# Dense-adjacency graph attention layer with layer normalization and a residual

A Trainium2 kernel in raw Bass, and a series of changes to it. Each change is traced through the code, then its result is given.

The kernel normalizes the rows of `x`, projects them into `haug`, and then takes one of two branches by the value `flag`: a fast masked aggregation or a general softmax. The slices fix H = 4, F = 128, HD = 32 and HA = 33, and the 4096 floats of `d_rows` equal `N // 2`, so N = 8192, NT = 64, BLOCKS = 16 and CHUNKS = 32. On the fast branch TensorE turns adjacency tiles in PSUM banks 6 and 7 and accumulates masked products in banks 0 to 5, while VectorE and ScalarE build the masks. In block b the two engines' `flush(b)` copies the accumulators of block b - 1 into views of `hbig`; `flush(0)` copies freshly cleared ones. GpSimd's `combine(b)` and `finish(b)` turn block b's copies into output rows, and counting semaphores such as `masks_used`, `acc_copied` and `acc_read` order the engines.

## The inputs

The reference program's inputs, by name, type and shape:

~~~text
x: float32 [8192, 128]
adj: float32 [8192, 8192]
L0_gnn_W: float32 [128, 128]
L0_gnn_a: float32 [64, 1]
L0_gnn_gamma: float32 [128]
L0_gnn_beta: float32 [128]
~~~

## The kernel

This version passes the check below.

~~~python
import math
import concourse.bass as bass
from concourse import mybir
from contextlib import ExitStack
RMAX = bass.bass_isa.ReduceOp.max
def kernel_body(nc, x, adj, W, a, gamma, beta, out):
    fp32 = mybir.dt.float32
    bf16 = mybir.dt.bfloat16
    fp16 = mybir.dt.float16
    ALU = mybir.AluOpType
    ACT = mybir.ActivationFunctionType
    AX = mybir.AxisListType
    P = 128
    N, F = x.shape
    HD = a.shape[0] // 2
    H = W.shape[1] // HD
    HA = HD + 1
    NT = N // P
    EPS = 1e-5
    SLOPE = 0.2
    RANGE = 14.0
    H_LOW, H_HIGH = 2.0 ** -3, 2.0 ** 5
    PG = 8
    PSTEPS = NT // PG
    SG = 16
    SSTEPS = NT // SG
    IB = 4
    BI = IB * P
    BLOCKS = N // BI
    CJ = 2
    LJ = 4
    NBUF = 4
    CPL = LJ // CJ
    CHUNKS = NT // CJ
    LOADS = NT // LJ
    WC = 4 * HA
    LO = 2048.0
    SCALE = 21 * math.log(2.0)
    DEEP = 4
    STATS_AT = 8
    ZH = H - 1
    ctx = ExitStack()
    with ctx:
        def sb(name, shape, dt):
            return ctx.enter_context(nc.sbuf_tensor(name, shape, dt))
        def sem(name):
            return ctx.enter_context(nc.semaphore(name))
        weights = sb("weights", [P, NT, H, WC], fp16)
        adj_in = sb("adj_in", [P, NBUF, IB, LJ * P], fp32)
        maskA = sb("maskA", [P, DEEP, CJ, BI], fp16)
        maskB = sb("maskB", [P, 2, H, CJ, BI], fp16)
        below = sb("below", [P, DEEP, ZH, CJ, BI], bf16)
        s_rows = sb("s_rows", [P, 2, H, BI], fp32)
        hbig = sb("hbig", [P, NT * H * HA], fp32)
        haug = hbig[:, :].rearrange("p (t h c) -> p t h c", h=H, c=HA)
        sd = sb("sd", [P, 2 * H, NT], fp32)
        negd = sb("negd", [P, NT, H], fp32)
        coefs = sb("coefs", [P, NT, H, 2], fp32)
        expU = sb("expU", [P, NT, H], fp32)
        expV = sb("expV", [P, NT, H], fp32)
        ident = sb("ident", [P, P], fp32)
        ident16 = sb("ident16", [P, P], bf16)
        ones = sb("ones", [P, P], fp32)
        zero16 = sb("zero16", [1, 512], fp16)
        gam = sb("gam", [P, F], fp32)
        bet = sb("bet", [P, F], fp32)
        small = sb("small", [P, 64], fp32)
        hsum = sb("hsum", [P, H * HA], fp32)
        zf = below[:, :, :, :, :].bitcast(fp32).rearrange("p a b c d -> p (a b c d)")
        bf = maskB[:, :, :, :, :].bitcast(fp32).rearrange("p a b c d -> p (a b c d)")
        wf = weights[:, :, :, :].bitcast(fp32).rearrange("p a b c -> p (a b c)")
        xin = wf[:, 0:NT * F].rearrange("p (t f) -> p t f", f=F)
        hn = wf[:, NT * F:2 * NT * F].rearrange("p (t f) -> p t f", f=F)
        place = [0]
        def take(n):
            place[0] += n
            assert place[0] <= zf.shape[1]
            return zf[:, place[0] - n:place[0]]
        hnT = take(2 * PG * P).rearrange("p (s t n) -> p s t n", s=2, n=P)
        Wsb = take(F)
        WT = take(F)
        WA = take(2 * H)
        Asd = take(2 * H)
        stats = take(NT * 6).rearrange("p (t c) -> p t c", c=6)
        mv = take(NT * 2).rearrange("p (t c) -> p t c", c=2)
        rstd = take(NT)
        nmr = take(NT)
        vpe = take(NT)
        epsc = sb("epsc", [P, SG], fp32)[:, :]
        mhalf = sb("mhalf", [P, SG], fp32)[:, :]
        mone = sb("mone", [P, IB * H], fp32)[:, :]
        WG = 4
        WSTEPS = NT // WG
        XN = WG * H * HA
        XW = 4
        xw = [bf[:, k * XN:(k + 1) * XN].rearrange("p (t h c) -> p t h c", h=H, c=HA) for k in range(XW)]
        sd_st = bf[:, XW * XN:XW * XN + 4 * P].rearrange("p (k n) -> p k n", n=P)
        o = XW * XN + 4 * P
        yv = bf[:, o:o + 2 * NT * H].rearrange("p (k h t) -> p k h t", h=H, k=2)
        o += 2 * NT * H
        hmax = bf[:, o:o + PSTEPS]
        LN_FLOATS = 4 * IB * F + 10 * IB
        def ln_buffers(region, at):
            def rows(k, n=1):
                return region[:, at + k * IB * F:at + (k + n) * IB * F]
            st = at + 4 * IB * F
            return {
                "feat": rows(0).rearrange("p (i f) -> p i f", f=F),
                "yout": rows(1).rearrange("p (i f) -> p i f", f=F),
                "x_res": rows(2, 2).rearrange("p (s i f) -> p s i f", s=2, f=F),
                "stats": region[:, st:st + 6 * IB].rearrange("p (i c) -> p i c", c=6),
                "mv": region[:, st + 6 * IB:st + 8 * IB].rearrange("p (i c) -> p i c", c=2),
                "lnst": region[:, st + 8 * IB:st + 10 * IB].rearrange("p (k i) -> p k i", i=IB),
            }
        e = 0
        sums = hbig[:, 0:IB * H * 2 * HA].rearrange("p (i h k c) -> p i h k c", h=H, k=2, c=HA)
        e += IB * H * 2 * HA
        uu = hbig[:, e:e + IB * H * HA].rearrange("p (i h c) -> p i h c", h=H, c=HA)
        e += IB * H * HA
        vv = hbig[:, e:e + IB * H * HA].rearrange("p (i h c) -> p i h c", h=H, c=HA)
        e += IB * H * HA
        ln_fast = ln_buffers(hbig[:, :], e)
        e += LN_FLOATS
        feat, x_res = ln_fast["feat"], ln_fast["x_res"]
        e0 = hbig[:, e:e + IB * H].rearrange("p (i h) -> p i h", h=H)
        e += IB * H
        assert e <= NT * H * HA
        logits = wf[:, 0:N]
        probs = wf[:, N:2 * N]
        cap = adj_in[:, :, :, :].rearrange("p a b c -> p (a b c)")[:, 0:N]
        d_rows = s_rows[:, :, :, :].rearrange("p a b c -> p (a b c)")
        DC = N // 2
        ln_gen = ln_buffers(bf, 0)
        probsT = maskA[:, :, :, :].bitcast(fp32).rearrange("p s u i -> p s (u i)")
        TG = 4
        GROUPS = NT // TG
        neg_max = small[:, 38:39]
        denom = small[:, 39:40]
        inv_denom = small[:, 40:41]
        flag = sb("flag", [P, 1], mybir.dt.int32)
        psum = ctx.enter_context(nc.psum_tensor("psum", [P, 8, 512], fp32))
        bank = [psum[:, i] for i in range(8)]
        ptr = [[bank[0], bank[1]], [bank[6], bank[7]]]
        ph = [bank[2], bank[3]]
        psd = bank[4]
        pmisc = bank[5]
        accA = [bank[i][:, 0:3 * WC].rearrange("p (h c) -> p h c", c=WC) for i in range(IB)]
        accB = [bank[4 + i][:, 0:2 * WC].rearrange("p (i c) -> p i c", c=WC) for i in range(IB // 2)]
        turned = [bank[6 + s][:, :].bitcast(bf16).rearrange("p (u i) -> p u i", i=BI) for s in range(2)]
        parts_A = psum[:, 0:IB, 0:3 * WC].rearrange("p i (g z c) -> p i g z c", z=2, c=HA)
        sums_A = sums[:, :, 0:3].rearrange("p i h k c -> p i (h k) c")
        sums_and_parts = [(sums_A, parts_A)]
        for q in range(IB // 2):
            parts_B = psum[:, 4 + q, 0:2 * WC].rearrange("p (i k z c) -> p i k z c", k=2, z=2, c=HA)
            sums_and_parts.append((sums[:, 2 * q:2 * q + 2, 3], parts_B))
        def acc(it, h):
            return accA[it][:, h, :] if h < 3 else accB[it // 2][:, it % 2, :]
        sd_dram = nc.dram_tensor("sd_scratch", [2 * H, N], fp32, kind="Internal").ap()
        consts_loaded = sem("consts_loaded")
        a_loaded = sem("a_loaded")
        consts_made = sem("consts_made")
        asd_clear = sem("asd_clear")
        wt_turned = sem("wt_turned")
        wt_copied = sem("wt_copied")
        wa_made = sem("wa_made")
        wa_copied = sem("wa_copied")
        x_loaded = [sem(f"x_loaded{i}") for i in range(SSTEPS)]
        stats_made = sem("stats_made")
        moments_made = sem("moments_made")
        norm_made = sem("norm_made")
        hn_made = sem("hn_made")
        hn_turned = sem("hn_turned")
        hnT_copied = sem("hnT_copied")
        h_made = sem("h_made")
        h_copied = sem("h_copied")
        hmax_made = sem("hmax_made")
        s_turned = sem("s_turned")
        s_copied = sem("s_copied")
        sd_stored = sem("sd_stored")
        col_max = sem("col_max")
        all_max = sem("all_max")
        bias_made = sem("bias_made")
        exps_made = sem("exps_made")
        expU_negated = sem("expU_negated")
        y_made = sem("y_made")
        coefs_made = sem("coefs_made")
        scaled = sem("scaled")
        hi_made = sem("hi_made")
        lo_made = sem("lo_made")
        hsum_made = sem("hsum_made")
        hsum_copied = sem("hsum_copied")
        adj_loaded = [sem(f"adj_loaded{i}") for i in range(NBUF)]
        rows_loaded = [sem(f"rows_loaded{i}") for i in range(2)]
        x_res_loaded = [sem(f"x_res_loaded{i}") for i in range(2)]
        tile_turned = sem("tile_turned")
        maskA_made = sem("maskA_made")
        below_made = sem("below_made")
        masks_made = sem("masks_made")
        masks_used = sem("masks_used")
        lows_copied = sem("lows_copied")
        acc_copied = sem("acc_copied")
        acc_read = sem("acc_read")
        pool_step = sem("pool_step")
        dve_step = sem("dve_step")
        flag_made = sem("flag_made")
        gen_adj = sem("gen_adj")
        gen_d = sem("gen_d")
        gen_d_used = sem("gen_d_used")
        gen_logits = sem("gen_logits")
        gen_probs = sem("gen_probs")
        gen_turned = sem("gen_turned")
        gen_copied = sem("gen_copied")
        gen_multiplied = sem("gen_multiplied")
        gen_summed = sem("gen_summed")
        gen_feat = sem("gen_feat")
        feat_made = sem("feat_made")
        feat_stats = sem("feat_stats")
        feat_moments = sem("feat_moments")
        y_stored = sem("y_stored")
        block = ctx.enter_context(nc.Block())
        def chain_on(eng, counter):
            count = [0]
            def step(ins):
                count[0] += 1
                ins.then_inc(counter, 1)
                eng.wait_ge(counter, count[0])
            return step
        def fast(eng):
            eng.wait_ge(flag_made, 1)
            return eng.value_load(flag[0:1, 0:1], min_val=0, max_val=1)
        @block.sync
        def _(sp):
            x_v = x.rearrange("(t p) f -> p t f", p=P)
            for g in range(SSTEPS):
                sp.dma_start(xin[:, g * SG:(g + 1) * SG], x_v[:, g * SG:(g + 1) * SG, :]).then_inc(x_loaded[g], 16)
            sp.dma_start(Wsb, W).then_inc(consts_loaded, 16)
            sp.dma_start(gam[:, :], gamma.partition_broadcast(P)).then_inc(consts_loaded, 16)
            sp.dma_start(bet[:, :], beta.partition_broadcast(P)).then_inc(consts_loaded, 16)
            sp.wait_ge(s_copied, 1)
            sp.dma_start(sd_dram.rearrange("(k h) (t p) -> (h t) k p", p=P, k=4), sd_st).then_inc(sd_stored, 16)
            sp.wait_ge(sd_stored, 16)
            adj_v = adj.rearrange("(b i p) j -> b p i j", i=IB, p=P)
            adj_t = adj.rearrange("(t p) j -> t p j", p=P)
            xr_v = x.rearrange("(b i p) f -> b p i f", i=IB, p=P)
            def block_loads(b, half):
                sp.wait_ge(acc_read, b + 1)
                sp.dma_start(s_rows[:, half], sd_dram[0:H, bass.ds(b * BI, BI)].partition_broadcast(P)).then_inc(rows_loaded[half], 16)
                with sp.Fori(0, LOADS // NBUF) as q:
                    for k in range(NBUF):
                        sp.wait_ge(tile_turned, b * CHUNKS + q * (NBUF * CPL) + (k + 1) * CPL)
                        sp.dma_start(adj_in[:, k], adj_v[b][:, :, bass.ds(q * (NBUF * LJ * P) + k * LJ * P, LJ * P)]).then_inc(adj_loaded[k], 16)
                sp.wait_ge(hsum_copied, 1)
                sp.dma_start(x_res[:, half], xr_v[b]).then_inc(x_res_loaded[half], 16)
            def general():
                sp.wait_ge(coefs_made, 1)
                sp.wait_ge(flag_made, 1)
                with sp.Fori(0, BLOCKS) as b:
                    sp.wait_ge(acc_read, b + 2)
                    sp.dma_start(ln_gen["x_res"][:, 0], xr_v[b]).then_inc(x_res_loaded[0], 16)
                    with sp.Fori(0, IB) as i:
                        sp.wait_ge(gen_feat, (b * IB + i) * H + 1)
                        sp.dma_start(cap, adj_t[b * IB + i]).then_inc(gen_adj, 16)
                        with sp.Fori(0, H) as h:
                            for c in range(2):
                                sp.wait_ge(gen_d_used, ((b * IB + i) * H + h) * 2 + (c + 1))
                                sp.dma_start(d_rows, sd_dram[bass.ds(h + H, 1), c * DC:(c + 1) * DC].partition_broadcast(P)).then_inc(gen_d, 16)
            takes = fast(sp)
            with sp.If(takes > 0):
                with sp.Fori(0, BLOCKS // 2) as bp:
                    for half in range(2):
                        block_loads(bp * 2 + half, half)
            with sp.Else():
                general()
        @block.gpsimd
        def _(pool):
            def chain():
                return chain_on(pool, pool_step)
            nc.gpsimd.memset(Asd, 0.0).then_inc(asd_clear, 1)
            nc.gpsimd.memset(ones[:, :], 1.0)
            nc.gpsimd.memset(zero16[:, :], 0.0)
            nc.gpsimd.memset(mhalf, -0.5)
            nc.gpsimd.memset(mone, -1.0)
            nc.gpsimd.memset(epsc, EPS)
            nc.gpsimd.memset(haug[:, :, :, HD:HA], 1.0)
            nc.gpsimd.memset(ident[:, :], 0.0).then_inc(pool_step, 1)
            pool.wait_ge(pool_step, 1)
            nc.gpsimd.affine_select(out=ident[:, :], in_=ident[:, :], compare_op=ALU.not_equal, fill=1.0,
                                    base=0, pattern=[[-1, P]], channel_multiplier=1).then_inc(pool_step, 1)
            pool.wait_ge(pool_step, 2)
            pool.sem_clear(pool_step)
            nc.gpsimd.tensor_copy(ident16[:, :], ident[:, :]).then_inc(consts_made, 1)
            pool.wait_ge(asd_clear, 1)
            a_v = a.rearrange("(k d) o -> k d o", k=2)
            for h in range(H):
                for k in range(2):
                    pool.dma_start(Asd[h * HD:(h + 1) * HD, k * H + h:k * H + h + 1], a_v[k]).then_inc(a_loaded, 16)
            for g in range(SSTEPS):
                ts = slice(g * SG, (g + 1) * SG)
                pool.wait_ge(moments_made, g + 1)
                step = chain()
                step(nc.gpsimd.tensor_tensor(vpe[:, ts], mv[:, ts, 1], epsc, ALU.add))
                step(nc.gpsimd.tensor_tensor(rstd[:, ts], vpe[:, ts], mhalf, ALU.pow))
                step(nc.gpsimd.tensor_tensor(nmr[:, ts], mv[:, ts, 0], rstd[:, ts], ALU.mult))
                pool.sem_clear(pool_step)
                nc.gpsimd.tensor_scalar(nmr[:, ts], nmr[:, ts], -1.0, None, ALU.mult).then_inc(norm_made, 1)
            pool.wait_ge(col_max, 3)
            nc.gpsimd.partition_all_reduce(small[:, 16:16 + 2 * H + 1], small[:, 0:2 * H + 1], P, RMAX).then_inc(all_max, 1)
            pool.wait_ge(consts_loaded, 48)
            pool.sem_inc(acc_read, 2)
            out_v = out.rearrange("(b i p) f -> b p i f", i=IB, p=P)
            def over(ap, n):
                return ap.unsqueeze(len(ap.shape)).broadcast_to(list(ap.shape) + [n])
            def finish(b, half, buf):
                feat, yout, mv, lnst = (buf[k] for k in ("feat", "yout", "mv", "lnst"))
                pool.wait_ge(feat_moments, b + 2)
                step = chain()
                nc.gpsimd.tensor_tensor(feat, feat, over(mv[:, :, 0], F), ALU.subtract)
                step(nc.gpsimd.tensor_tensor(lnst[:, 0], mv[:, :, 1], epsc[:, 0:IB], ALU.add))
                step(nc.gpsimd.tensor_tensor(lnst[:, 1], lnst[:, 0], mhalf[:, 0:IB], ALU.pow))
                step(nc.gpsimd.tensor_tensor(feat, feat, over(lnst[:, 1], F), ALU.mult))
                step(nc.gpsimd.tensor_tensor(feat, feat, gam[:, :].unsqueeze(1).broadcast_to([P, IB, F]), ALU.mult))
                step(nc.gpsimd.tensor_tensor(feat, feat, bet[:, :].unsqueeze(1).broadcast_to([P, IB, F]), ALU.add))
                pool.sem_clear(pool_step)
                nc.gpsimd.tensor_tensor(yout, feat, buf["x_res"][:, half], ALU.add).then_inc(acc_read, 1)
                pool.wait_ge(acc_read, b + 3)
                pool.dma_start(out_v[b], yout).then_inc(y_stored, 16)
                pool.wait_ge(y_stored, b * 16 + 16)
            def combine(b):
                hs_b = hsum[:, :].rearrange("p (h c) -> p h c", c=HA).unsqueeze(1).broadcast_to([P, IB, H, HA])
                pool.wait_ge(acc_copied, b + 2)
                step = chain()
                step(nc.gpsimd.tensor_tensor(sums.rearrange("p i h k c -> p (i h k) c"), sums.rearrange("p i h k c -> p (i h k) c"),
                                             over(coefs[:, bass.ds(b * IB, IB)].rearrange("p i h k -> p (i h k)"), HA), ALU.mult))
                step(nc.gpsimd.tensor_tensor(uu, sums[:, :, :, 0], sums[:, :, :, 1], ALU.add))
                step(nc.gpsimd.tensor_scalar(e0, uu[:, :, :, HD], 0.0, None, ALU.is_equal))
                step(nc.gpsimd.tensor_tensor(vv, hs_b, over(e0, HA), ALU.mult))
                step(nc.gpsimd.tensor_tensor(uu, uu, vv, ALU.add))
                step(nc.gpsimd.tensor_tensor(e0, uu[:, :, :, HD], mone.rearrange("p (i h) -> p i h", h=H), ALU.pow))
                pool.sem_clear(pool_step)
                nc.gpsimd.tensor_tensor(feat.rearrange("p i (h c) -> p i h c", c=HD), uu[:, :, :, 0:HD],
                                        over(e0, HD), ALU.mult).then_inc(feat_made, 1)
            takes = fast(pool)
            with pool.If(takes > 0):
                pool.wait_ge(hsum_copied, 1)
                pool.wait_ge(coefs_made, 1)
                nc.gpsimd.memset(feat, 0.0).then_inc(feat_made, 1)
                with pool.Fori(0, BLOCKS // 2) as bp:
                    for half in range(2):
                        pool.wait_ge(x_res_loaded[half], bp * 16 + 16)
                        combine(bp * 2 + half)
                        finish(bp * 2 + half, half, ln_fast)
            with pool.Else():
                with pool.Fori(0, BLOCKS) as b:
                    pool.wait_ge(x_res_loaded[0], b * 16 + 16)
                    finish(b, 0, ln_gen)
        @block.vector
        def _(dve):
            dve.sem_inc(masks_made, DEEP)
            dve.sem_inc(maskA_made, 1)
            for g in range(SSTEPS):
                dve.wait_ge(x_loaded[g], 16)
                for t in range(g * SG, (g + 1) * SG):
                    last = nc.vector.bn_stats(stats[:, t], xin[:, t])
                last.then_inc(stats_made, 1)
                dve.wait_ge(stats_made, g + 1)
                for t in range(g * SG, (g + 1) * SG):
                    last = nc.vector.bn_aggr(mv[:, t], stats[:, t])
                last.then_inc(moments_made, 1)
            dve.wait_ge(wt_turned, 1)
            nc.vector.tensor_copy(WT, pmisc[:, 0:F]).then_inc(wt_copied, 1)
            dve.wait_ge(wa_made, 1)
            nc.vector.tensor_copy(WA, pmisc[:, F:F + 2 * H]).then_inc(wa_copied, 1)
            def max_h(st):
                dve.wait_ge(h_copied, st + 1)
                nc.vector.tensor_reduce(hmax[:, st:st + 1], haug[:, st * PG:(st + 1) * PG, :, 0:HD], axis=AX.XYZ, op=ALU.max,
                                        apply_absolute_value=True).then_inc(hmax_made, 1)
            LAG = 2
            for st in range(PSTEPS + LAG):
                if st < PSTEPS:
                    dve.wait_ge(hn_turned, st + 1)
                    if st >= 2:
                        dve.wait_ge(h_made, st - 1)
                    for i in range(2):
                        last = nc.vector.tensor_copy(hnT[:, st % 2, 4 * i:4 * i + 4],
                                                     ptr[st % 2][i][:, :].rearrange("p (t n) -> p t n", n=P))
                    last.then_inc(hnT_copied, 1)
                if st >= LAG:
                    max_h(st - LAG)
            dve.wait_ge(h_copied, PSTEPS)
            dve.wait_ge(hmax_made, PSTEPS)
            nc.vector.tensor_reduce(small[:, 0:H], sd[:, H:2 * H, :], axis=AX.X, op=ALU.max).then_inc(col_max, 1)
            nc.vector.tensor_reduce(small[:, H:2 * H], sd[:, H:2 * H, :], axis=AX.X, op=ALU.min, negate=True).then_inc(col_max, 1)
            nc.vector.tensor_reduce(small[:, 2 * H:2 * H + 1], hmax, axis=AX.X, op=ALU.max).then_inc(col_max, 1)
            dve.wait_ge(s_turned, 1)
            nc.vector.tensor_copy(sd_st, pmisc[:, 0:4 * P].rearrange("p (k n) -> p k n", n=P)).then_inc(s_copied, 1)
            nc.vector.tensor_scalar(negd[:, :, :].rearrange("p t h -> p h t"), sd[:, H:2 * H, :], -1.0, None, ALU.mult)
            dve.wait_ge(all_max, 1)
            nc.vector.tensor_scalar(small[:, 56:60], small[:, 16:16 + H], -1.0, SCALE, ALU.mult, ALU.add)
            nc.vector.tensor_scalar(small[:, 60:64], small[:, 16:16 + H], -SLOPE, SCALE, ALU.mult, ALU.add).then_inc(bias_made, 1)
            for h in range(H):
                nc.vector.tensor_scalar(yv[:, 0, h], sd[:, h, :], small[:, 16 + h:17 + h], 0.0, ALU.add, ALU.min)
                last = nc.vector.tensor_scalar(yv[:, 1, h], sd[:, h, :], small[:, 16 + h:17 + h], 0.0, ALU.add, ALU.max)
            last.then_inc(y_made, 1)
            step = chain_on(dve, dve_step)
            nc.vector.tensor_scalar(small[:, 36:37], small[:, 24:25], H_HIGH, None, ALU.is_le)
            nc.vector.tensor_scalar(small[:, 37:38], small[:, 24:25], H_LOW, None, ALU.is_ge)
            step(nc.vector.tensor_tensor(small[:, 32:36], small[:, 16:16 + H], small[:, 16 + H:16 + 2 * H], ALU.add))
            step(nc.vector.tensor_scalar(small[:, 32:36], small[:, 32:36], RANGE, None, ALU.is_le))
            step(nc.vector.tensor_reduce(small[:, 41:42], small[:, 32:38], axis=AX.X, op=ALU.min))
            nc.vector.tensor_copy(flag[:, :], small[:, 41:42]).then_inc(flag_made, 1)
            dve.sem_clear(dve_step)
            def row_stats(buf):
                for i in range(IB):
                    last = nc.vector.bn_stats(buf["stats"][:, i], buf["feat"][:, i])
                last.then_inc(feat_stats, 1)
            def row_moments(buf):
                dve.wait_ge(feat_stats, 1)
                dve.sem_clear(feat_stats)
                for i in range(IB):
                    last = nc.vector.bn_aggr(buf["mv"][:, i], buf["stats"][:, i])
                last.then_inc(feat_moments, 1)
            def general():
                dve.wait_ge(coefs_made, 1)
                dve.wait_ge(sd_stored, 16)
                dve.sem_inc(gen_d_used, 1)
                dve.sem_inc(gen_feat, 1)
                dve.sem_inc(feat_moments, 1)
                BIG = 9e15
                with dve.Fori(0, BLOCKS) as b:
                    with dve.Fori(0, IB) as i:
                        t = b * IB + i
                        dve.wait_ge(acc_read, b + 2)
                        dve.wait_ge(gen_adj, t * 16 + 16)
                        step = chain_on(dve, dve_step)
                        step(nc.vector.tensor_scalar(cap, cap, 0.0, 2 * BIG, ALU.is_gt, ALU.mult))
                        step(nc.vector.tensor_scalar(cap, cap, -BIG, None, ALU.add))
                        dve.sem_clear(dve_step)
                        with dve.Fori(0, H) as h:
                            m = t * H + h
                            step = chain_on(dve, dve_step)
                            for c in range(2):
                                part = logits[:, c * DC:(c + 1) * DC]
                                dve.wait_ge(gen_d, m * 32 + (c + 1) * 16)
                                nc.vector.tensor_scalar(part, d_rows, sd[:, bass.ds(h, 1), bass.ds(t, 1)].squeeze(2), None,
                                                        ALU.add).then_inc(gen_d_used, 1)
                                dve.wait_ge(gen_d_used, m * 2 + (c + 2))
                                step(nc.vector.scalar_tensor_tensor(part, part, SLOPE, part, ALU.mult, ALU.max))
                                step(nc.vector.tensor_tensor(part, part, cap[:, c * DC:(c + 1) * DC], ALU.min))
                            nc.vector.tensor_reduce(neg_max, logits, axis=AX.X, op=ALU.max, negate=True).then_inc(gen_logits, 1)
                            dve.sem_clear(dve_step)
                            for g in range(GROUPS):
                                dve.wait_ge(gen_turned, m * GROUPS + (g + 1))
                                if g >= 2:
                                    dve.wait_ge(gen_multiplied, m * GROUPS + (g - 1))
                                nc.vector.tensor_copy(probsT[:, g % 2], bank[6 + g % 2][:, :]).then_inc(gen_copied, 1)
                            dve.wait_ge(gen_summed, m + 1)
                            step = chain_on(dve, dve_step)
                            step(nc.vector.reciprocal(inv_denom, denom))
                            dve.sem_clear(dve_step)
                            nc.vector.tensor_scalar(ln_gen["feat"][:, bass.ds(i, 1), bass.ds(h * HD, HD)].squeeze(1), bank[0][:, 0:HD],
                                                    inv_denom, None, ALU.mult).then_inc(gen_feat, 1)
                    dve.wait_ge(gen_feat, b * (IB * H) + (IB * H + 1))
                    row_stats(ln_gen)
                    row_moments(ln_gen)
            takes = fast(dve)
            with dve.If(takes > 0):
                dve.wait_ge(exps_made, 1)
                nc.vector.tensor_scalar(expU[:, :, :], expU[:, :, :], -1.0, None, ALU.mult).then_inc(expU_negated, 1)
                dve.wait_ge(expU_negated, 1)
                with dve.Fori(0, WSTEPS // 2) as g2:
                    for q in range(2):
                        g = g2 * 2 + q
                        for k, ex in enumerate((expU, expV)):
                            nc.vector.tensor_tensor(xw[2 * q + k], haug[:, bass.ds(g * WG, WG)],
                                                    ex[:, bass.ds(g * WG, WG), :].unsqueeze(3).broadcast_to([P, WG, H, HA]),
                                                    ALU.mult).then_inc(scaled, 1)
                    for q in range(2):
                        g = g2 * 2 + q
                        for k in range(2):
                            dve.wait_ge(hi_made, g * 2 + (k + 1))
                            nc.vector.scalar_tensor_tensor(weights[:, bass.ds(g * WG, WG), :, (2 * k + 1) * HA:(2 * k + 2) * HA],
                                                           weights[:, bass.ds(g * WG, WG), :, 2 * k * HA:(2 * k + 1) * HA], -LO,
                                                           xw[2 * q + k], ALU.mult, ALU.add).then_inc(lo_made, 1)
                    dve.wait_ge(lo_made, g2 * 4 + 4)
                dve.wait_ge(hsum_made, 1)
                nc.vector.tensor_copy(hsum[:, :], pmisc[:, 0:H * HA]).then_inc(hsum_copied, 1)
                dve.wait_ge(coefs_made, 1)
                dve.wait_ge(sd_stored, 16)
                def edges(c, k):
                    dve.wait_ge(tile_turned, c + (2 * NBUF + 1))
                    dve.wait_ge(masks_used, c + 1)
                    nc.vector.tensor_scalar(maskA[:, k % DEEP], turned[k % 2], 0.0, 1.0, ALU.is_le, ALU.subtract).then_inc(maskA_made, 1)
                def masks(c, k, half, next_edges=True):
                    dve.wait_ge(masks_used, c + (DEEP - 1))
                    dve.wait_ge(maskA_made, c + 2)
                    for u in range(CJ):
                        jt = k * CJ + u
                        nc.vector.scalar_tensor_tensor(maskB[:, k % 2, 0, u], s_rows[:, half, 0], negd[:, jt:jt + 1, 0],
                                                       maskA[:, k % DEEP, u], ALU.is_lt, ALU.logical_and)
                    if next_edges:
                        edges(c + 1, k + 1)
                    dve.wait_ge(below_made, c + 1)
                    nc.vector.tensor_tensor(maskB[:, k % 2, H - ZH:H].rearrange("p h u i -> p h (u i)"),
                                            below[:, k % DEEP].rearrange("p h u i -> p h (u i)"),
                                            maskA[:, k % DEEP].rearrange("p u i -> p (u i)").unsqueeze(1).broadcast_to([P, ZH, CJ * BI]),
                                            ALU.logical_and).then_inc(masks_made, 1)
                def flush(b):
                    dve.wait_ge(lows_copied, b + 1)
                    for dst, src in sums_and_parts:
                        last = nc.vector.tensor_tensor(dst, src[:, :, :, 0], dst, ALU.add)
                    last.then_inc(acc_copied, 1)
                def attend(b, half, loads, last=False):
                    dve.wait_ge(rows_loaded[half], loads)
                    for k in range(CHUNKS):
                        masks(b * CHUNKS + k, k, half, next_edges=not (last and k == CHUNKS - 1))
                        if k == 0:
                            flush(b)
                        if k == STATS_AT:
                            dve.wait_ge(feat_made, b + 1)
                            row_stats(ln_fast)
                        if k == STATS_AT + 1:
                            row_moments(ln_fast)
                edges(0, 0)
                with dve.Fori(0, BLOCKS // 2 - 1) as bp:
                    for half in range(2):
                        attend(bp * 2 + half, half, bp * 16 + 16)
                for half in range(2):
                    attend(BLOCKS - 2 + half, half, 8 * BLOCKS, last=half == 1)
                flush(BLOCKS)
                dve.wait_ge(feat_made, BLOCKS + 1)
                row_stats(ln_fast)
                row_moments(ln_fast)
            with dve.Else():
                general()
        @block.scalar
        def _(act):
            LAG = 2
            for st in range(PSTEPS + LAG):
                if st < PSTEPS:
                    act.wait_ge(norm_made, st * PG // SG + 1)
                    for t in range(st * PG, (st + 1) * PG):
                        last = nc.scalar.activation(hn[:, t], xin[:, t], ACT.Relu, bias=nmr[:, t:t + 1], scale=rstd[:, t:t + 1])
                    last.then_inc(hn_made, 1)
                if st >= LAG:
                    t0 = (st - LAG) * PG
                    act.wait_ge(h_made, st - LAG + 1)
                    for i in range(2):
                        nc.scalar.activation(haug[:, t0 + 4 * i:t0 + 4 * i + 4, :, 0:HD],
                                             ph[i][:, :].rearrange("p (t h c) -> p t h c", h=H, c=HD), ACT.Copy)
                    nc.scalar.activation(sd[:, :, t0:t0 + PG], psd[:, 0:PG * 2 * H].rearrange("p (t c) -> p c t", c=2 * H),
                                         ACT.Copy).then_inc(h_copied, 1)
            act.wait_ge(bias_made, 1)
            for h in range(H):
                nc.scalar.activation(expU[:, :, h], sd[:, H + h, :], ACT.Exp, bias=small[:, 56 + h:57 + h])
                last = nc.scalar.activation(expV[:, :, h], sd[:, H + h, :], ACT.Exp, bias=small[:, 60 + h:61 + h], scale=SLOPE)
            last.then_inc(exps_made, 1)
            act.wait_ge(y_made, 1)
            nc.scalar.activation(coefs[:, :, :, 0].rearrange("p t h -> p h t"), yv[:, 0], ACT.Exp, scale=1.0 - SLOPE)
            nc.scalar.activation(coefs[:, :, :, 1].rearrange("p t h -> p h t"), yv[:, 1], ACT.Exp, scale=SLOPE - 1.0).then_inc(coefs_made, 1)
            def general():
                with act.Fori(0, NT * H) as m:
                    act.wait_ge(gen_logits, m + 1)
                    nc.scalar.activation(probs, logits, ACT.Exp, bias=neg_max, accum_out=denom).then_inc(gen_probs, 1)
            takes = fast(act)
            with act.If(takes > 0):
                with act.Fori(0, WSTEPS // 2) as g2:
                    for q in range(2):
                        for k in range(2):
                            act.wait_ge(scaled, g2 * 4 + (2 * q + k + 1))
                            nc.scalar.activation(weights[:, bass.ds((g2 * 2 + q) * WG, WG), :, 2 * k * HA:(2 * k + 1) * HA],
                                                 xw[2 * q + k], ACT.Copy, scale=1.0 / LO).then_inc(hi_made, 1)
                def flush(b):
                    act.wait_ge(masks_used, b * CHUNKS + DEEP)
                    act.wait_ge(acc_read, b + 1)
                    for dst, src in sums_and_parts:
                        last = nc.scalar.activation(dst, src[:, :, :, 1], ACT.Copy, scale=1.0 / LO)
                    last.then_inc(lows_copied, 1)
                def compare(c, k, half):
                    act.wait_ge(masks_made, c + 1)
                    for u in range(CJ):
                        for z in range(ZH):
                            h = H - ZH + z
                            last = nc.scalar.activation(below[:, k % DEEP, z, u], s_rows[:, half, h], ACT.Relu,
                                                        bias=negd[:, k * CJ + u:k * CJ + u + 1, h], scale=-1.0)
                    last.then_inc(below_made, 1)
                with act.Fori(0, BLOCKS // 2) as bp:
                    for half in range(2):
                        b = bp * 2 + half
                        act.wait_ge(rows_loaded[half], bp * 16 + 16)
                        for k in range(CHUNKS):
                            compare(b * CHUNKS + k, k, half)
                            if k == 1:
                                if half == 0:
                                    act.wait_ge(hsum_copied, 1)
                                flush(b)
                flush(BLOCKS)
            with act.Else():
                general()
        @block.tensor
        def _(pe):
            pe.sem_inc(tile_turned, 2 * NBUF)
            pe.wait_ge(consts_made, 1)
            pe.wait_ge(consts_loaded, 48)
            nc.tensor.transpose(pmisc[:, 0:F], Wsb, ident[:, :]).then_inc(wt_turned, 1)
            pe.wait_ge(wt_copied, 1)
            pe.wait_ge(a_loaded, 16 * 2 * H)
            nc.tensor.matmul(pmisc[:, F:F + 2 * H], WT, Asd, start=True, stop=True).then_inc(wa_made, 1)
            pe.wait_ge(wa_copied, 1)
            def turn_rows(st):
                pe.wait_ge(hn_made, st + 1)
                if st >= 2:
                    pe.wait_ge(hnT_copied, st - 1)
                for t in range(PG):
                    last = nc.tensor.transpose(ptr[st % 2][t // 4][:, (t % 4) * P:(t % 4 + 1) * P], hn[:, st * PG + t], ident[:, :])
                last.then_inc(hn_turned, 1)
            turn_rows(0)
            for st in range(PSTEPS):
                if st + 1 < PSTEPS:
                    turn_rows(st + 1)
                pe.wait_ge(hnT_copied, st + 1)
                if st >= 1:
                    pe.wait_ge(h_copied, st)
                for t in range(PG):
                    nc.tensor.matmul(ph[t // 4][:, (t % 4) * F:(t % 4 + 1) * F], hnT[:, st % 2, t], Wsb, start=True, stop=True)
                    last = nc.tensor.matmul(psd[:, t * 2 * H:(t + 1) * 2 * H], hnT[:, st % 2, t], WA, start=True, stop=True)
                last.then_inc(h_made, 1)
            pe.wait_ge(h_copied, PSTEPS)
            for k in range(4):
                last = nc.tensor.transpose(pmisc[:, k * P:(k + 1) * P], sd[:, 2 * k:2 * k + 2, :].rearrange("p h t -> p (h t)"), ident[:, :])
            last.then_inc(s_turned, 1)
            def general():
                with pe.Fori(0, BLOCKS * IB) as t:
                    with pe.Fori(0, H) as h:
                        m = t * H + h
                        pe.wait_ge(gen_probs, m + 1)
                        def turn_probs(g):
                            if g >= 2:
                                pe.wait_ge(gen_copied, m * GROUPS + (g - 1))
                            for u in range(TG):
                                j = (g * TG + u) * P
                                last = nc.tensor.transpose(bank[6 + g % 2][:, u * P:(u + 1) * P], probs[:, j:j + P], ident[:, :])
                            last.then_inc(gen_turned, 1)
                        turn_probs(0)
                        for g in range(GROUPS):
                            if g + 1 < GROUPS:
                                turn_probs(g + 1)
                            pe.wait_ge(gen_copied, m * GROUPS + (g + 1))
                            for u in range(TG):
                                last = nc.tensor.matmul(bank[0][:, 0:HD], probsT[:, g % 2, u * P:(u + 1) * P],
                                                        haug[:, g * TG + u, bass.ds(h, 1), 0:HD].squeeze(1),
                                                        start=g + u == 0, stop=g * TG + u == NT - 1)
                            last.then_inc(gen_multiplied, 1)
                        pe.drain().then_inc(gen_summed, 1)
            takes = fast(pe)
            with pe.If(takes > 0):
                pe.wait_ge(s_copied, 1)
                for t in range(NT):
                    last = nc.tensor.matmul(pmisc[:, 0:H * HA], ones[:, :], hbig[:, t * H * HA:(t + 1) * H * HA],
                                            start=t == 0, stop=t == NT - 1)
                last.then_inc(hsum_made, 1)
                pe.wait_ge(hsum_copied, 1)
                def turn(slot, k, cc):
                    a16 = adj_in[:, k].bitcast(bf16)
                    for u in range(CJ):
                        for it in range(IB):
                            j0 = 2 * (cc * CJ + u) * P
                            last = nc.tensor.transpose(turned[slot][:, u, it * P:(it + 1) * P],
                                                       a16[:, it, j0 + 1:j0 + 2 * P:2], ident16[:, :])
                    last.then_inc(tile_turned, 1)
                def clear():
                    for i in range(6):
                        last = nc.tensor.matmul(bank[i][:, :], zero16[0:1, 0:P], zero16[0:1, :], start=True, stop=False,
                                                skip_group_check=True)
                    return last
                def products(c, k):
                    pe.wait_ge(masks_made, c + (DEEP + 1))
                    for u in range(CJ):
                        w = weights[:, k * CJ + u]
                        for it in range(IB):
                            cols = slice(it * P, (it + 1) * P)
                            mA = maskA[:, k % DEEP, u, cols]
                            nc.tensor.matmul(accA[it][:, :, 0:2 * HA], mA, w[:, 0:3, 0:2 * HA], start=False, stop=False,
                                             skip_group_check=True)
                            nc.tensor.matmul(accB[it // 2][:, it % 2, 0:2 * HA], mA, w[:, 3, 0:2 * HA], start=False, stop=False,
                                             skip_group_check=True)
                            for h in range(H):
                                last = nc.tensor.matmul(acc(it, h), maskB[:, k % 2, h, u, cols], w[:, h], start=False, stop=False,
                                                        skip_group_check=True)
                    last.then_inc(masks_used, 1)
                def attend(b, last=False):
                    for k in range(CHUNKS):
                        ahead = k + 2
                        load, part = divmod(ahead, CPL)
                        if not (last and ahead >= CHUNKS):
                            if part == 0:
                                pe.wait_ge(adj_loaded[load % NBUF], b * (16 * LOADS // NBUF) + 16 * (load // NBUF + 1))
                            pe.wait_ge(maskA_made, b * CHUNKS + (k + 2))
                            turn(ahead % 2, load % NBUF, part)
                        if k == 0:
                            pe.wait_ge(acc_copied, b + 1)
                            clear()
                        products(b * CHUNKS + k, k)
                clear().then_inc(masks_used, DEEP)
                pe.wait_ge(adj_loaded[0], 16)
                turn(0, 0, 0)
                turn(1, 0, 1)
                with pe.Fori(0, BLOCKS - 1) as b:
                    attend(b)
                attend(BLOCKS - 1, last=True)
            with pe.Else():
                general()
_INS = ["x", "adj", "L0_gnn_W", "L0_gnn_a", "L0_gnn_gamma", "L0_gnn_beta"]
def kernel(**inputs):
    import numpy as _np
    import concourse.bacc as _bacc
    from concourse import mybir as _mybir
    from concourse.bass_utils import run_bass_kernel_spmd as _run
    nc = _bacc.Bacc("TRN2", target_bir_lowering=False, num_devices=1)
    arrays, args = {}, []
    for name in _INS:
        arr = _np.ascontiguousarray(inputs[name])
        arrays[f"in_{name}_dram"] = arr
        args.append(nc.dram_tensor(f"in_{name}_dram", arr.shape, _mybir.dt.from_np(arr.dtype), kind="ExternalInput").ap())
    o = nc.dram_tensor("out_0_dram", arrays["in_x_dram"].shape, _mybir.dt.float32, kind="ExternalOutput").ap()
    kernel_body(nc, *args, o)
    r = _run(nc, [arrays], core_ids=[0])
    return r.results[0]["out_0_dram"]
~~~

## The check

Each version is built for the chip and then run in the instruction-level simulator with its race detector on. The run must end, and the outputs must be finite and agree with the reference within bounds. A version can fail by a data race (a PSUM bank conflict among them), a semaphore race, a deadlock, NaN or inf, wrong values, a read of memory that it has not written, or a refusal by the build. The simulator fills memory that was never written with NaN and refuses most reads of bytes that still belong to an earlier tile.

## Change 1, to the kernel above

This one passes the check and is taken as given; some later changes start from it.

~~~diff
--- before.py
+++ after.py
@@ -114,6 +114,8 @@
             }
         e = 0
         sums = hbig[:, 0:IB * H * 2 * HA].rearrange("p (i h k c) -> p i h k c", h=H, k=2, c=HA)
+        e += IB * H * 2 * HA
+        lows = hbig[:, e:e + IB * H * 2 * HA].rearrange("p (i h k c) -> p i h k c", h=H, k=2, c=HA)
         e += IB * H * 2 * HA
         uu = hbig[:, e:e + IB * H * HA].rearrange("p (i h c) -> p i h c", h=H, c=HA)
         e += IB * H * HA
~~~

## Change 2, on top of change 1

~~~diff
--- before.py
+++ after.py
@@ -149,12 +149,12 @@
         accA = [bank[i][:, 0:3 * WC].rearrange("p (h c) -> p h c", c=WC) for i in range(IB)]
         accB = [bank[4 + i][:, 0:2 * WC].rearrange("p (i c) -> p i c", c=WC) for i in range(IB // 2)]
         turned = [bank[6 + s][:, :].bitcast(bf16).rearrange("p (u i) -> p u i", i=BI) for s in range(2)]
-        parts_A = psum[:, 0:IB, 0:3 * WC].rearrange("p i (g z c) -> p i g z c", z=2, c=HA)
-        sums_A = sums[:, :, 0:3].rearrange("p i h k c -> p i (h k) c")
-        sums_and_parts = [(sums_A, parts_A)]
-        for q in range(IB // 2):
-            parts_B = psum[:, 4 + q, 0:2 * WC].rearrange("p (i k z c) -> p i k z c", k=2, z=2, c=HA)
-            sums_and_parts.append((sums[:, 2 * q:2 * q + 2, 3], parts_B))
+        def copies(dst, z):
+            yield (dst[:, :, 0:3].rearrange("p i h k c -> p i (h k) c"),
+                   psum[:, 0:IB, 0:3 * WC].rearrange("p i (g z c) -> p i g z c", z=2, c=HA)[:, :, :, z])
+            for q in range(IB // 2):
+                yield (dst[:, 2 * q:2 * q + 2, 3],
+                       psum[:, 4 + q, 0:2 * WC].rearrange("p (i k z c) -> p i k z c", k=2, z=2, c=HA)[:, :, :, z])
         def acc(it, h):
             return accA[it][:, h, :] if h < 3 else accB[it // 2][:, it % 2, :]
         sd_dram = nc.dram_tensor("sd_scratch", [2 * H, N], fp32, kind="Internal").ap()
@@ -199,7 +199,6 @@
         below_made = sem("below_made")
         masks_made = sem("masks_made")
         masks_used = sem("masks_used")
-        lows_copied = sem("lows_copied")
         acc_copied = sem("acc_copied")
         acc_read = sem("acc_read")
         pool_step = sem("pool_step")
@@ -329,8 +328,10 @@
                 pool.wait_ge(y_stored, b * 16 + 16)
             def combine(b):
                 hs_b = hsum[:, :].rearrange("p (h c) -> p h c", c=HA).unsqueeze(1).broadcast_to([P, IB, H, HA])
-                pool.wait_ge(acc_copied, b + 2)
+                pool.wait_ge(acc_copied, b * 2 + 4)
                 step = chain()
+                step(nc.gpsimd.tensor_tensor(sums.rearrange("p i h k c -> p (i h k c)"), sums.rearrange("p i h k c -> p (i h k c)"),
+                                             lows.rearrange("p i h k c -> p (i h k c)"), ALU.add))
                 step(nc.gpsimd.tensor_tensor(sums.rearrange("p i h k c -> p (i h k) c"), sums.rearrange("p i h k c -> p (i h k) c"),
                                              over(coefs[:, bass.ds(b * IB, IB)].rearrange("p i h k -> p (i h k)"), HA), ALU.mult))
                 step(nc.gpsimd.tensor_tensor(uu, sums[:, :, :, 0], sums[:, :, :, 1], ALU.add))
@@ -507,9 +508,10 @@
                                             maskA[:, k % DEEP].rearrange("p u i -> p (u i)").unsqueeze(1).broadcast_to([P, ZH, CJ * BI]),
                                             ALU.logical_and).then_inc(masks_made, 1)
                 def flush(b):
-                    dve.wait_ge(lows_copied, b + 1)
-                    for dst, src in sums_and_parts:
-                        last = nc.vector.tensor_tensor(dst, src[:, :, :, 0], dst, ALU.add)
+                    dve.wait_ge(masks_used, b * CHUNKS + DEEP)
+                    dve.wait_ge(acc_read, b + 1)
+                    for dst, src in copies(sums, 0):
+                        last = nc.vector.tensor_copy(dst, src)
                     last.then_inc(acc_copied, 1)
                 def attend(b, half, loads, last=False):
                     dve.wait_ge(rows_loaded[half], loads)
@@ -574,9 +576,9 @@
                 def flush(b):
                     act.wait_ge(masks_used, b * CHUNKS + DEEP)
                     act.wait_ge(acc_read, b + 1)
-                    for dst, src in sums_and_parts:
-                        last = nc.scalar.activation(dst, src[:, :, :, 1], ACT.Copy, scale=1.0 / LO)
-                    last.then_inc(lows_copied, 1)
+                    for dst, src in copies(lows, 1):
+                        last = nc.scalar.activation(dst, src, ACT.Copy, scale=1.0 / LO)
+                    last.then_inc(acc_copied, 1)
                 def compare(c, k, half):
                     act.wait_ge(masks_made, c + 1)
                     for u in range(CJ):
@@ -699,7 +701,7 @@
                             pe.wait_ge(maskA_made, b * CHUNKS + (k + 2))
                             turn(ahead % 2, load % NBUF, part)
                         if k == 0:
-                            pe.wait_ge(acc_copied, b + 1)
+                            pe.wait_ge(acc_copied, b * 2 + 2)
                             clear()
                         products(b * CHUNKS + k, k)
                 clear().then_inc(masks_used, DEEP)
~~~

The change lets VectorE copy the high parts into `sums` while ScalarE copies the scaled low parts into `lows`, both counting on `acc_copied`, and has `combine` add the two. Two things are to be checked: whether the two `flush` functions are kept from accessing one PSUM bank at once, and whether the new `acc_copied` thresholds are reached only after both engines have finished the same block.

Both `flush` functions open with the same waits: `masks_used` at `b * CHUNKS + DEEP` and `acc_read` at `b + 1`. The first pair from `copies` then reads `psum[:, 0:IB, ...]`, banks 0 to 3 on all 128 partitions, on VectorE with z = 0 and on ScalarE with z = 1.

For b = 0 the first `clear()` adds 4 to `masks_used` and GpSimd adds 2 to `acc_read`, which meets both waits on both engines. VectorE's latest tie to ScalarE is `dve.wait_ge(below_made, c + 1)`, which covers `compare` of chunk 0, but ScalarE's `flush` follows `compare` of chunk 1. ScalarE's wait there, `masks_made` at 2, is met by the initial DEEP = 4. Both engines can therefore read bank 0 at once. The Trainium skill's page "PSUM — Partial Sum Buffer" counts two reads of one bank and quadrant as a collision even in disjoint columns, with wrong data returned.

The thresholds hold: each block adds two counts, and TensorE's wait for `b * 2 + 2` keeps either engine from counting a block ahead.

Verdict: it fails with a data race.

Result: the version failed with a data race.

~~~text
PsumBankConflict: PSUM bank conflict (core 0): DVE READ(psum) and the earlier Activation READ(psum) both use PSUM bank 0, partitions 0-31, and nothing orders them: the earlier instruction is Activation instruction #143 and engine DVE is only synchronized with Activation instructions through #136. Two engines may not access one 2048-byte PSUM bank within the same 32-partition quadrant at the same time, reads included and whether or not their bytes overlap (here partitions 0-127 on Activation and 0-127 on DVE): the bank is one single-ported RAM per partition and the hardware does not arbitrate. On trn2 the NEFF runs to completion and NRT reports TRAINIUM_NC_ERROR_TYPE_PSUM_COLLISION (NRT_EXEC_COMPLETED_WITH_ERR, code 1004), a colliding read can return corrupted data and a colliding Activation or DVE write is mostly dropped; measured for every pairing of a PE write, an Activation read or write and a DVE read or write in one block, clean across quadrants and across banks. Order the two with a semaphore wait, or put them on different banks. (neuron-cc's scheduler fences such pairs, in a pass concourse does not run; Tile serializes the accesses to each PSUM bank.)
[cut]
~~~

## Change 3, on top of change 1

~~~diff
--- before.py
+++ after.py
@@ -149,12 +149,11 @@
         accA = [bank[i][:, 0:3 * WC].rearrange("p (h c) -> p h c", c=WC) for i in range(IB)]
         accB = [bank[4 + i][:, 0:2 * WC].rearrange("p (i c) -> p i c", c=WC) for i in range(IB // 2)]
         turned = [bank[6 + s][:, :].bitcast(bf16).rearrange("p (u i) -> p u i", i=BI) for s in range(2)]
-        parts_A = psum[:, 0:IB, 0:3 * WC].rearrange("p i (g z c) -> p i g z c", z=2, c=HA)
-        sums_A = sums[:, :, 0:3].rearrange("p i h k c -> p i (h k) c")
-        sums_and_parts = [(sums_A, parts_A)]
-        for q in range(IB // 2):
-            parts_B = psum[:, 4 + q, 0:2 * WC].rearrange("p (i k z c) -> p i k z c", k=2, z=2, c=HA)
-            sums_and_parts.append((sums[:, 2 * q:2 * q + 2, 3], parts_B))
+        def copies(dst, z, q):
+            yield (dst[:, 2 * q:2 * q + 2, 0:3].rearrange("p i h k c -> p i (h k) c"),
+                   psum[:, 2 * q:2 * q + 2, 0:3 * WC].rearrange("p i (g z c) -> p i g z c", z=2, c=HA)[:, :, :, z])
+            yield (dst[:, 2 * q:2 * q + 2, 3],
+                   psum[:, 4 + q, 0:2 * WC].rearrange("p (i k z c) -> p i k z c", k=2, z=2, c=HA)[:, :, :, z])
         def acc(it, h):
             return accA[it][:, h, :] if h < 3 else accB[it // 2][:, it % 2, :]
         sd_dram = nc.dram_tensor("sd_scratch", [2 * H, N], fp32, kind="Internal").ap()
@@ -329,8 +328,10 @@
                 pool.wait_ge(y_stored, b * 16 + 16)
             def combine(b):
                 hs_b = hsum[:, :].rearrange("p (h c) -> p h c", c=HA).unsqueeze(1).broadcast_to([P, IB, H, HA])
-                pool.wait_ge(acc_copied, b + 2)
+                pool.wait_ge(acc_copied, b * 2 + 4)
                 step = chain()
+                step(nc.gpsimd.tensor_tensor(sums.rearrange("p i h k c -> p (i h k c)"), sums.rearrange("p i h k c -> p (i h k c)"),
+                                             lows.rearrange("p i h k c -> p (i h k c)"), ALU.add))
                 step(nc.gpsimd.tensor_tensor(sums.rearrange("p i h k c -> p (i h k) c"), sums.rearrange("p i h k c -> p (i h k) c"),
                                              over(coefs[:, bass.ds(b * IB, IB)].rearrange("p i h k -> p (i h k)"), HA), ALU.mult))
                 step(nc.gpsimd.tensor_tensor(uu, sums[:, :, :, 0], sums[:, :, :, 1], ALU.add))
@@ -507,9 +508,12 @@
                                             maskA[:, k % DEEP].rearrange("p u i -> p (u i)").unsqueeze(1).broadcast_to([P, ZH, CJ * BI]),
                                             ALU.logical_and).then_inc(masks_made, 1)
                 def flush(b):
-                    dve.wait_ge(lows_copied, b + 1)
-                    for dst, src in sums_and_parts:
-                        last = nc.vector.tensor_tensor(dst, src[:, :, :, 0], dst, ALU.add)
+                    dve.wait_ge(masks_used, b * CHUNKS + DEEP)
+                    dve.wait_ge(acc_read, b + 1)
+                    for dst, src in copies(sums, 0, 1):
+                        nc.vector.tensor_copy(dst, src)
+                    for dst, src in copies(lows, 1, 1):
+                        last = nc.vector.tensor_scalar(dst, src, 1.0 / LO, None, ALU.mult)
                     last.then_inc(acc_copied, 1)
                 def attend(b, half, loads, last=False):
                     dve.wait_ge(rows_loaded[half], loads)
@@ -574,9 +578,11 @@
                 def flush(b):
                     act.wait_ge(masks_used, b * CHUNKS + DEEP)
                     act.wait_ge(acc_read, b + 1)
-                    for dst, src in sums_and_parts:
-                        last = nc.scalar.activation(dst, src[:, :, :, 1], ACT.Copy, scale=1.0 / LO)
-                    last.then_inc(lows_copied, 1)
+                    for dst, src in copies(sums, 0, 0):
+                        nc.scalar.activation(dst, src, ACT.Copy)
+                    for dst, src in copies(lows, 1, 0):
+                        last = nc.scalar.activation(dst, src, ACT.Copy, scale=1.0 / LO)
+                    last.then_inc(acc_copied, 1)
                 def compare(c, k, half):
                     act.wait_ge(masks_made, c + 1)
                     for u in range(CJ):
@@ -699,7 +705,7 @@
                             pe.wait_ge(maskA_made, b * CHUNKS + (k + 2))
                             turn(ahead % 2, load % NBUF, part)
                         if k == 0:
-                            pe.wait_ge(acc_copied, b + 1)
+                            pe.wait_ge(acc_copied, b * 2 + 2)
                             clear()
                         products(b * CHUNKS + k, k)
                 clear().then_inc(masks_used, DEEP)
~~~

The change splits the accumulator copies by row tiles, ScalarE taking `q` = 0 and VectorE `q` = 1 for both `sums` and `lows`, and has `combine` add the two. Two things are to be checked: whether the banks that the two `flush` functions read are disjoint and together cover all accumulators, and whether `acc_copied` reaches each new threshold only after both engines have copied that block.

`accA[it]` is bank `it` for four row tiles, and `accB` is banks 4 and 5 with two row tiles each. `copies(dst, z, q)` reads banks 2q and 2q + 1 and bank 4 + q: 0, 1 and 4 on ScalarE, 2, 3 and 5 on VectorE. The six banks are covered for z = 0 and z = 1 with none shared, and the destinations are row tiles 0 and 1 against 2 and 3.

Each `flush(b)` adds one count per engine, on its last copy; the Trainium skill's page "PSUM — Partial Sum Buffer" calls both queues strict FIFO. `flush(b + 1)` needs `masks_used` at `(b + 1) * CHUNKS + DEEP`, so all 32 `products` of block b, which follow a `clear()` that waited for `b * 2 + 2`. Neither engine can count a block ahead, so that value takes both `flush(b)`, and `b * 2 + 4` takes both `flush(b + 1)`, which copy block b for `combine(b)`.

`flush(b + 2)` waits for `acc_read` at b + 3, the initial 2 plus `finish(0)` to `finish(b)`, so `combine(b)` has read `sums` and `lows` before they are overwritten.

Verdict: it passes the check.

Result: the version passed the check.

## Change 4, on top of change 3

~~~diff
--- before.py
+++ after.py
@@ -22,7 +22,7 @@
     H_LOW, H_HIGH = 2.0 ** -3, 2.0 ** 5
     PG = 8
     PSTEPS = NT // PG
-    SG = 16
+    SG = 8
     SSTEPS = NT // SG
     IB = 4
     BI = IB * P
@@ -38,6 +38,7 @@
     SCALE = 21 * math.log(2.0)
     DEEP = 4
     STATS_AT = 8
+    FLUSH_AT = 2
     ZH = H - 1
     ctx = ExitStack()
     with ctx:
@@ -157,10 +158,12 @@
         def acc(it, h):
             return accA[it][:, h, :] if h < 3 else accB[it // 2][:, it % 2, :]
         sd_dram = nc.dram_tensor("sd_scratch", [2 * H, N], fp32, kind="Internal").ap()
+        w_loaded = sem("w_loaded")
         consts_loaded = sem("consts_loaded")
         a_loaded = sem("a_loaded")
         consts_made = sem("consts_made")
         asd_clear = sem("asd_clear")
+        ones_made = sem("ones_made")
         wt_turned = sem("wt_turned")
         wt_copied = sem("wt_copied")
         wa_made = sem("wa_made")
@@ -198,7 +201,6 @@
         below_made = sem("below_made")
         masks_made = sem("masks_made")
         masks_used = sem("masks_used")
-        lows_copied = sem("lows_copied")
         acc_copied = sem("acc_copied")
         acc_read = sem("acc_read")
         pool_step = sem("pool_step")
@@ -232,9 +234,14 @@
         @block.sync
         def _(sp):
             x_v = x.rearrange("(t p) f -> p t f", p=P)
-            for g in range(SSTEPS):
+            sp.dma_start(Wsb, W).then_inc(w_loaded, 16)
+            sp.wait_ge(asd_clear, 1)
+            a_v = a.rearrange("(k d) o -> k d o", k=2)
+            for h in range(H):
+                for k in range(2):
+                    sp.dma_start(Asd[h * HD:(h + 1) * HD, k * H + h:k * H + h + 1], a_v[k]).then_inc(a_loaded, 16)
+            for g in range(1, SSTEPS):
                 sp.dma_start(xin[:, g * SG:(g + 1) * SG], x_v[:, g * SG:(g + 1) * SG, :]).then_inc(x_loaded[g], 16)
-            sp.dma_start(Wsb, W).then_inc(consts_loaded, 16)
             sp.dma_start(gam[:, :], gamma.partition_broadcast(P)).then_inc(consts_loaded, 16)
             sp.dma_start(bet[:, :], beta.partition_broadcast(P)).then_inc(consts_loaded, 16)
             sp.wait_ge(s_copied, 1)
@@ -277,12 +284,8 @@
             def chain():
                 return chain_on(pool, pool_step)
             nc.gpsimd.memset(Asd, 0.0).then_inc(asd_clear, 1)
-            nc.gpsimd.memset(ones[:, :], 1.0)
-            nc.gpsimd.memset(zero16[:, :], 0.0)
             nc.gpsimd.memset(mhalf, -0.5)
-            nc.gpsimd.memset(mone, -1.0)
             nc.gpsimd.memset(epsc, EPS)
-            nc.gpsimd.memset(haug[:, :, :, HD:HA], 1.0)
             nc.gpsimd.memset(ident[:, :], 0.0).then_inc(pool_step, 1)
             pool.wait_ge(pool_step, 1)
             nc.gpsimd.affine_select(out=ident[:, :], in_=ident[:, :], compare_op=ALU.not_equal, fill=1.0,
@@ -290,11 +293,10 @@
             pool.wait_ge(pool_step, 2)
             pool.sem_clear(pool_step)
             nc.gpsimd.tensor_copy(ident16[:, :], ident[:, :]).then_inc(consts_made, 1)
-            pool.wait_ge(asd_clear, 1)
-            a_v = a.rearrange("(k d) o -> k d o", k=2)
-            for h in range(H):
-                for k in range(2):
-                    pool.dma_start(Asd[h * HD:(h + 1) * HD, k * H + h:k * H + h + 1], a_v[k]).then_inc(a_loaded, 16)
+            nc.gpsimd.memset(mone, -1.0)
+            nc.gpsimd.memset(zero16[:, :], 0.0)
+            nc.gpsimd.memset(ones[:, :], 1.0)
+            nc.gpsimd.memset(haug[:, :, :, HD:HA], 1.0).then_inc(ones_made, 1)
             for g in range(SSTEPS):
                 ts = slice(g * SG, (g + 1) * SG)
                 pool.wait_ge(moments_made, g + 1)
@@ -306,7 +308,7 @@
                 nc.gpsimd.tensor_scalar(nmr[:, ts], nmr[:, ts], -1.0, None, ALU.mult).then_inc(norm_made, 1)
             pool.wait_ge(col_max, 3)
             nc.gpsimd.partition_all_reduce(small[:, 16:16 + 2 * H + 1], small[:, 0:2 * H + 1], P, RMAX).then_inc(all_max, 1)
-            pool.wait_ge(consts_loaded, 48)
+            pool.wait_ge(consts_loaded, 32)
             pool.sem_inc(acc_read, 2)
             out_v = out.rearrange("(b i p) f -> b p i f", i=IB, p=P)
             def over(ap, n):
@@ -360,6 +362,10 @@
         def _(dve):
             dve.sem_inc(masks_made, DEEP)
             dve.sem_inc(maskA_made, 1)
+            dve.wait_ge(wt_turned, 1)
+            nc.vector.tensor_copy(WT, pmisc[:, 0:F]).then_inc(wt_copied, 1)
+            dve.wait_ge(wa_made, 1)
+            nc.vector.tensor_copy(WA, pmisc[:, F:F + 2 * H]).then_inc(wa_copied, 1)
             for g in range(SSTEPS):
                 dve.wait_ge(x_loaded[g], 16)
                 for t in range(g * SG, (g + 1) * SG):
@@ -369,10 +375,6 @@
                 for t in range(g * SG, (g + 1) * SG):
                     last = nc.vector.bn_aggr(mv[:, t], stats[:, t])
                 last.then_inc(moments_made, 1)
-            dve.wait_ge(wt_turned, 1)
-            nc.vector.tensor_copy(WT, pmisc[:, 0:F]).then_inc(wt_copied, 1)
-            dve.wait_ge(wa_made, 1)
-            nc.vector.tensor_copy(WA, pmisc[:, F:F + 2 * H]).then_inc(wa_copied, 1)
             def max_h(st):
                 dve.wait_ge(h_copied, st + 1)
                 nc.vector.tensor_reduce(hmax[:, st:st + 1], haug[:, st * PG:(st + 1) * PG, :, 0:HD], axis=AX.XYZ, op=ALU.max,
@@ -540,6 +542,7 @@
                 general()
         @block.scalar
         def _(act):
+            act.dma_start(xin[:, 0:SG], x.rearrange("(t p) f -> p t f", p=P)[:, 0:SG, :]).then_inc(x_loaded[0], 16)
             LAG = 2
             for st in range(PSTEPS + LAG):
                 if st < PSTEPS:
@@ -597,7 +600,7 @@
                         act.wait_ge(rows_loaded[half], bp * 16 + 16)
                         for k in range(CHUNKS):
                             compare(b * CHUNKS + k, k, half)
-                            if k == 1:
+                            if k == FLUSH_AT:
                                 if half == 0:
                                     act.wait_ge(hsum_copied, 1)
                                 flush(b)
@@ -608,7 +611,7 @@
         def _(pe):
             pe.sem_inc(tile_turned, 2 * NBUF)
             pe.wait_ge(consts_made, 1)
-            pe.wait_ge(consts_loaded, 48)
+            pe.wait_ge(w_loaded, 16)
             nc.tensor.transpose(pmisc[:, 0:F], Wsb, ident[:, :]).then_inc(wt_turned, 1)
             pe.wait_ge(wt_copied, 1)
             pe.wait_ge(a_loaded, 16 * 2 * H)
@@ -705,7 +708,7 @@
                             pe.wait_ge(maskA_made, b * CHUNKS + (k + 2))
                             turn(ahead % 2, load % NBUF, part)
                         if k == 0:
-                            pe.wait_ge(acc_copied, b * 2 + 2)
+                            pe.wait_ge(acc_copied, b + 1)
                             clear()
                         products(b * CHUNKS + k, k)
                 clear().then_inc(masks_used, DEEP)
~~~

The change reorders the prologue's loads, memsets and weight preparation, halves `SG`, moves ScalarE's `flush` to `FLUSH_AT`, drops `lows_copied`, and alters the `acc_copied` wait before `clear()`. Two things are to be checked: whether `ones`, `zero16` and the last column of `haug` are written before their readers run, and whether `acc_copied` at `b + 1` means that both engines have copied the accumulators.

GpSimd now issues the memsets of `zero16`, `ones` and the last column of `haug` after `consts_made`. Their readers all stand behind `fast(...)`, which waits for `flag_made`. VectorE raises that after `dve.wait_ge(all_max, 1)`, and GpSimd raises `all_max` from `partition_all_reduce`, later in its own queue. By the Trainium skill's "GPSIMD Engine Reference" each core starts an instruction once its share of the previous one is finished, and completion needs all eight cores. These writes come first.

ScalarE's `flush(b)` copies banks 0, 1 and 4, VectorE's copies 2, 3 and 5, and each adds one to `acc_copied`. TensorE now waits for `b + 1` before `clear()`, which is 1 at b = 0. Both `flush(0)` wait for `masks_used` and `acc_read`, not for each other, so either can supply that 1 while the other is still copying. `clear()` then writes all six banks, including those being read.

At b = 1 the wait asks for 2, which the two `flush(0)` counts already give, so block 0's accumulators can be zeroed uncopied. The wait at b = 0 comes earlier in TensorE's program and breaks first.

Verdict: it fails with a semaphore race.

Result: the version failed with a semaphore race.

~~~text
SemaphoreRace: PE (I-3751) waits for semaphore $155 acc_copied >= 1, which can be met by Activation (I-2808) (incremented it to 1) and also by DVE (I-989) (incremented it to 2): on hardware the wait may pass after either.
~~~

## Change 5, on top of change 3

~~~diff
--- before.py
+++ after.py
@@ -328,10 +328,8 @@
                 pool.wait_ge(y_stored, b * 16 + 16)
             def combine(b):
                 hs_b = hsum[:, :].rearrange("p (h c) -> p h c", c=HA).unsqueeze(1).broadcast_to([P, IB, H, HA])
-                pool.wait_ge(acc_copied, b * 2 + 4)
+                pool.wait_ge(acc_copied, b + 2)
                 step = chain()
-                step(nc.gpsimd.tensor_tensor(sums.rearrange("p i h k c -> p (i h k c)"), sums.rearrange("p i h k c -> p (i h k c)"),
-                                             lows.rearrange("p i h k c -> p (i h k c)"), ALU.add))
                 step(nc.gpsimd.tensor_tensor(sums.rearrange("p i h k c -> p (i h k) c"), sums.rearrange("p i h k c -> p (i h k) c"),
                                              over(coefs[:, bass.ds(b * IB, IB)].rearrange("p i h k -> p (i h k)"), HA), ALU.mult))
                 step(nc.gpsimd.tensor_tensor(uu, sums[:, :, :, 0], sums[:, :, :, 1], ALU.add))
~~~

The change removes the addition of `lows` to `sums` from `combine` and makes its wait on `acc_copied` `b + 2` in place of `b * 2 + 4`. Two things are to be checked: whether `sums` alone holds the complete accumulator values that the later steps need, and whether `acc_copied` at `b + 2` means that both `flush` functions have written the block that `combine` reads.

`copies(sums, 0, q)` fills `sums` with the products of the fp16 leading parts, and `copies(lows, 1, q)` fills `lows` with the remainders' products times `1.0 / LO`. Without the addition, `combine` works on `sums` lacking the remainders. That is a fault of values, visible only in finished outputs.

Each `flush(b)` gives `acc_copied` two counts, and block 0's results are copied by `flush(1)`. `combine(0)` now waits for 2, which the two `flush(0)` counts meet. It starts when `x_res_loaded[0]` reaches 16, a load that SP issues once `tile_turned` is 32, so with 24 chunks of block 0 turned.

ScalarE's `flush(1)` waits for `masks_used` at 36 and `acc_read` at 2. `pool.sem_inc(acc_read, 2)` met the second before the loop, and VectorE's `feat_made` wait in block 0 asks for 1, which the memset gives. `flush(1)` is thus unordered with `combine(0)`: ScalarE can overwrite `sums` while GpSimd's addition into `uu` reads it. VectorE's `flush(1)` opens with the same waits, and the first write to `sums` by either engine precedes the third `acc_copied` count, so the race is met before `combine(1)`'s wait for 3, which either engine could satisfy.

Verdict: it fails with a data race.

Result: the version failed with a data race.

~~~text
RaceCondition: Single-core race (core 0)
WRITE(hbig) without proper synchronization with prior op READ(hbig) which is Pool instruction #45, but this WRITE is only synchronized with Pool instructions through #42.
Prior Instruction I-396 :  PL TensorTensor wait:S[pool_step]>=1 out=[dt.float32@hbig_set+2112:[[8448, 128], [1, 528]]] in=[dt.float32@hbig_set:[[8448, 128], [66, 16], [1, 33]], dt.float32@hbig_set+33:[[8448, 128], [66, 16], [1, 33]]] op=AluOpType.add  update:S[pool_step]++1
Current Instruction I-3035 : ACT Activation wait:S[acc_read]>=R[Activation_tmp_3032] out=[dt.float32@hbig_set:[[8448, 128], [264, 2], [1, 198]]] in=[dt.float32@psum_set:[[4096, 128], [512, 2], [66, 6], [1, 33]], 0, 1, 0] func=ActivationFunctionType.Copy 
~~~

## Change 6, on top of change 3

~~~diff
--- before.py
+++ after.py
@@ -198,7 +198,6 @@
         below_made = sem("below_made")
         masks_made = sem("masks_made")
         masks_used = sem("masks_used")
-        lows_copied = sem("lows_copied")
         acc_copied = sem("acc_copied")
         acc_read = sem("acc_read")
         pool_step = sem("pool_step")
@@ -705,7 +704,7 @@
                             pe.wait_ge(maskA_made, b * CHUNKS + (k + 2))
                             turn(ahead % 2, load % NBUF, part)
                         if k == 0:
-                            pe.wait_ge(acc_copied, b * 2 + 2)
+                            pe.wait_ge(acc_copied, b + 1)
                             clear()
                         products(b * CHUNKS + k, k)
                 clear().then_inc(masks_used, DEEP)
~~~

The change deletes the declaration of `lows_copied` and makes TensorE's wait on `acc_copied` before `clear()` `b + 1` in place of `b * 2 + 2`. Two things are to be checked: whether no instruction still refers to `lows_copied`, and whether `acc_copied` at `b + 1` means, for every block, that both `flush` functions have finished reading the accumulators that `clear()` zeroes.

In the version it starts from, both `flush` functions end with `last.then_inc(acc_copied, 1)`, and TensorE and GpSimd wait on `acc_copied`. The name `lows_copied` stands only in the deleted declaration, so every remaining name still resolves.

`acc_copied` rises by two per block: once when ScalarE has copied banks 0, 1 and 4, once when VectorE has copied banks 2, 3 and 5. Before `clear()` TensorE now waits for `b + 1`. At b = 0 that is 1. Both `flush(0)` wait for `masks_used` at 4 and `acc_read` at 1, and neither waits for the other. Whichever ends first lifts the count to 1, and TensorE goes on while the other is still reading its three banks. `clear()` writes all six.

For b of 1 and more, the earlier blocks have already given 2b counts, and 2b is not below `b + 1`. The wait then says nothing about `flush(b)`, and `clear()` can zero block b - 1's results before they are copied. The ambiguous wait of block 0 comes first in TensorE's program.

Verdict: it fails with a semaphore race.

Result: the version failed with a semaphore race.

~~~text
SemaphoreRace: PE (I-3703) waits for semaphore $149 acc_copied >= 1, which can be met by Activation (I-2751) (incremented it to 1) and also by DVE (I-942) (incremented it to 2): on hardware the wait may pass after either.
~~~
